# A change to a kernel

A Trainium2 kernel in raw Bass. Each change is traced through the code before it is run; then its result is given, and at the end why.

## The inputs

From the reference program:

~~~python
kernel_name = 'mk_vit_tower_cls_d1_tok_img768_r4_bedf93'
~~~

The reference program's inputs, by name, type and shape:

~~~text
x: float32 [32, 3, 112, 112]
cls_tok: float32 [1, 1, 192]
L0_tok_w0: float32 [12, 3, 3, 3]
L0_tok_s0: float32 [12]
L0_tok_b0: float32 [12]
L0_tok_wdw: float32 [588, 1, 3, 3]
L0_tok_sdw: float32 [588]
L0_tok_bdw: float32 [588]
L0_tok_wpw: float32 [588, 12, 1, 1]
L0_tok_spw: float32 [588]
L0_tok_bpw: float32 [588]
L0_tok_w1: float32 [48, 12, 4, 4]
L0_tok_s1: float32 [48]
L0_tok_b1: float32 [48]
L0_tok_w2: float32 [48, 48, 2, 2]
L0_tok_s2: float32 [48]
L0_tok_b2: float32 [48]
L0_tok_w3: float32 [192, 48, 2, 2]
L0_tok_s3: float32 [192]
L0_tok_b3: float32 [192]
L0_attn_w1: float32 [16, 3]
L0_attn_b1: float32 [16]
L0_attn_w2: float32 [16, 16]
L0_attn_b2: float32 [16]
L0_attn_w3: float32 [192, 16]
L0_attn_b3: float32 [192]
L0_attn_freq: float32 [16]
L0_attn_deltas_abs: float32 [192]
L0_attn_bias: float32 [192]
L0_ffn_ln1_g: float32 [192]
L0_ffn_ln1_b: float32 [192]
L0_ffn_qkv_w: float32 [576, 192]
L0_ffn_proj_w: float32 [192, 192]
L0_ffn_proj_b: float32 [192]
L0_ffn_ln2_g: float32 [192]
L0_ffn_ln2_b: float32 [192]
L0_ffn_gate_w: float32 [8, 192]
L0_ffn_gate_b: float32 [8]
L0_ffn_w1: float32 [8, 768, 192]
L0_ffn_b1: float32 [8, 768]
L0_ffn_w2: float32 [8, 192, 768]
L0_ffn_b2: float32 [8, 192]
~~~

## The kernel

This version passes the check below. Parts that the changes do not touch are left out, as marked.

~~~python
import numpy as np
import concourse.bass as bass
from concourse import mybir
from contextlib import ExitStack
F32 = mybir.dt.float32
F32R = mybir.dt.float32r
U32 = mybir.dt.uint32
ALU = mybir.AluOpType
ACT = mybir.ActivationFunctionType
AX = mybir.AxisListType
B = 32
CI, C1, C2, D = 3, 12, 48, 192
G = 7
RS = 16
HW = RS // 2
NT = 2 * G
KX = 3 * (HW + 4) * CI
MA = C1 * (HW + 2)
MI = C1 * HW
N = B * RS
WR = 4 * MI + 4
TOK = G * G + 1
P2 = 64
PR = P2 + TOK
PT = 2 * TOK
NP = B // 2
QP = 4
DC = D // 2
NH, HD = 12, 16
HH = NH // 2
HID, NE = 768, 8
FC = HID // 128
TT = B * TOK // 128 + 1
TP = TT * 128
LAST = B * TOK - (TT - 1) * 128
GROUPS = [(t[0] * 128, min(len(t) * 128, B * TOK - t[0] * 128), t) for t in (range(0, 4), range(4, 7), range(7, 10), range(10, TT))]
NG = len(GROUPS)
LEAD = 3
KL = 2 * TOK
EPS = 1e-5
MAGIC = 12582912.0
TWO_PI_HI = 6.28125
TWO_PI_LO = 2 * np.pi - 6.28125
PI_MAX = 3.1415925
PK = dict(w0=(0, MA), w1=(120, 4 * 96), w2=(504, 2 * C2), w3=(600, 2 * D), eye=(984, 128), v=(1112, 12), g=(1124, 2 * NE), gb=(1140, NE))
PKW = 1148
QK = dict(qkv=(0, 2 * 3 * D), pw=(1152, 2 * D), gate=(1536, 2 * NE), ln=(1552, 8), mask=(1560, HH),
          k3=(1566, 6), t=(1572, TOK), w3=(1622, D), f=(1814, 85))
QKW = 1899
HV = HD + 1
def tower(nc, xtiles, wreg, pack, qpack, rows, b2, ew1, ew2, cls, s3, b3, iota, kd, td, hd, rd, out):
    ctx = ExitStack()
    with ctx:
        def sb(name, shape, dt=F32):
            return ctx.enter_context(nc.sbuf_tensor(name, shape, dt))
        def sem(name):
            return ctx.enter_context(nc.semaphore(name))
# ... lines 58 to 64 left out
        nhalf = sb("nhalf", [PR, NP])
        junk = sb("junk", [1, 1])
        x1 = sb("x1", [PR, D])
        H = sb("H", [PR, NP, D])
# ... lines 69 to 76 left out
        with ExitStack() as now:
            T = now.enter_context(nc.sbuf_tensor("T", [PR, D, TOK], F32))
# ... lines 79 to 84 left out
        with ExitStack() as now:
            def early(name, shape, dt=F32):
                return now.enter_context(nc.sbuf_tensor(name, shape, dt))
# ... lines 88 to 92 left out
            A = early("A", [MA, G, B, RS + 2])
# ... lines 94 to 110 left out
        rs = sb("rs", [PR, NP])
        st2 = sb("st2", [PR, 12])
        mx = sb("mx", [PR, NH])
        ri = sb("ri", [PR, NH])
        xAh, xAl, xBs = (sb(n, [128, TP], F32R) for n in ("xAh", "xAl", "xBs"))
        with ExitStack() as now:
            def middle(name, shape):
                return now.enter_context(nc.sbuf_tensor(name, shape, F32))
            U = middle("U", [PR, D, NP])
            X1 = middle("X1", [PR, NP, D])
            z1 = middle("z1", [PR, D])
            xT = middle("xT", [DC, 2, PR])
            qT = middle("qT", [DC, 2, PR])
            kb = middle("kb", [DC, 2, HH, PR])
            V = middle("V", [PR, NP, NH, HV])
            Sc = middle("Sc", [PR, NH, TOK])
            Pb = middle("Pb", [PR, NH, PR])
            Pt = middle("Pt", [PR, NH, PR])
            o1 = middle("o1", [PR, D])
            oT = middle("oT", [DC, 2, PR])
            z2 = middle("z2", [PR, 256])
        hf = sb("hf", [128, 2, 512])
        hh, hl = sb("hh", [128, 2, FC, 512], F32R), sb("hl", [128, 2, FC, 512], F32R)
        ps = ctx.enter_context(nc.psum_tensor("ps", [128, 8, 512], F32))
        def pkc(name, r, a=0, b=None):
            o, w = PK[name]
            return pk[0:r, o + a:o + (w if b is None else b)]
        def qkc(name, a=0, b=None, r=96):
            o, w = QK[name]
            return qk[0:r, o + a:o + (w if b is None else b)]
# ... lines 141 to 157 left out
        s_pb0, s_ph2 = sem("s_pb0"), sem("s_ph2")
        s_va, s_rs, s_pow = sem("s_va"), sem("s_rs"), sem("s_pow")
        s_lc, s_lcv = sem("s_lc"), sem("s_lcv")
        s_z, s_zT, s_xT = sem("s_z"), sem("s_zT"), sem("s_xT")
        s_k, s_v, s_q, s_kb, s_V = (sem(n) for n in ("s_k", "s_v", "s_q", "s_kb", "s_V"))
        s_S, s_mx, s_sub, s_exp = (sem(n) for n in ("s_S", "s_mx", "s_sub", "s_exp"))
        s_PT, s_Pt, s_O, s_ri, s_o1, s_OT, s_oT = (sem(n) for n in ("s_PT", "s_Pt", "s_O", "s_ri", "s_o1", "s_OT", "s_oT"))
        s_pj, s_x1, s_st, s_R, s_z2, s_z2T, s_x2T = (sem(n) for n in
            ("s_pj", "s_x1", "s_st", "s_R", "s_z2", "s_z2T", "s_x2T"))
        s_rd, s_rl = sem("s_rd"), sem("s_rl")
# ... lines 168 to 173 left out
        def stages(i):
            return [not isinstance(i, int) or 0 <= i - j < NP for j in range(6)]
        def chunks_before(step):
            return (step[0] * (2 * NG) + step[1]) * FC
        def tiles_before(step):
            return (step[0] * 2 + step[1] // NG) * TT + GROUPS[step[1] % NG][2][0]
        def expert_of(step):
            return step[0] * 2 + step[1] // NG
        def is_one(step, last):
            return isinstance(step[0], int) and step[0] == 0 and step[1] <= last
# ... lines 184 to 186 left out
            def load_region(gy, it):
                r = it * G + gy
                sp.dma_start(xin[:, gy], xtiles[bass.ds(r, 1)].rearrange("o p (s n) -> (o p) s n", s=2)).then_inc(s_x[gy], 16)
                sp.dma_start(wr[:, gy], wreg[bass.ds(r, 1)].rearrange("o p n -> (o p) n")).then_inc(s_w[gy], 16)
            def store_tokens(it):
                sp.wait_ge(s_hs, it + 1)
                for g in range(G):
                    sp.dma_start(hd[:, bass.ds(it + 1 + g * G, 1), :],
                                 hs[32 * (g % 4):32 * (g % 4) + B, g // 4, :].rearrange("b (o c) -> b o c", o=1)
                                 ).then_inc(s_hd, 16)
# ... lines 197 to 210 left out
            def next_region(gy, it):
                sp.wait_ge(s_D, it * NT + 2 * gy + 2)
                load_region(gy, it + 1)
# ... lines 214 to 235 left out
            def load_expert(e):
                sp.dma_start(w1f[:, :, :], ew1[bass.ds(e, 1)].rearrange("o p (k n) -> (o p) k n", k=2)).then_inc(s_wf, 16)
                sp.dma_start(w2f[:, :], ew2[bass.ds(e, 1)].rearrange("o p n -> (o p) n")).then_inc(s_wf, 16)
# ... lines 239 to 265 left out
        def _(pe):
            mm = nc.tensor.matmul
            def conv0(k, it):
                t = it * NT + k
                gy, half = k % NT // 2, k % 2
                pe.wait_ge(s_xsp, t + 1)
                if k >= 2:
                    pe.wait_ge(s_A, t - 1)
                o = ps[0:MA, k % 2, 0:N]
                mm(o, w0h[:, :], xh[:, k % 2, :], start=True, stop=False)
                mm(o, w0l[:, :], xh[:, k % 2, :], start=False, stop=False)
                mm(o, w0h[:, :], xl[:, k % 2, :], start=False, stop=True).then_inc(s_conv0, 1)
# ... lines 278 to 316 left out
            def conv2(it):
                pe.wait_ge(s_E, (it + 1) * G)
                for half in range(2):
                    for dy in range(2):
                        last = mm(ps[64 * half:64 * half + C2, 7, 0:G * 64], pkc("w2", 96, dy * C2, dy * C2 + C2),
                                  Et[:, :, half].rearrange("p g b (o d) -> p g (b o) d", d=2)[:, :, :, dy],
                                  start=(dy == 0), stop=(dy == 1))
                last.then_inc(s_conv2, 1)
            def conv3(it):
                pe.wait_ge(s_F, it + 1)
                for g, n in ((0, 4), (1, 3)):
                    for dy in range(2):
                        last = mm(ps[0:32 * n, 7, g * D:(g + 1) * D],
                                  Ft[:, 4 * g:4 * g + n, :].rearrange("p g (b d) -> p (g b) d", d=2)[:, :, dy],
                                  pkc("w3", 112, dy * D, dy * D + D), start=(dy == 0), stop=(dy == 1))
                last.then_inc(s_conv3, 1)
# ... lines 333 to 349 left out
            def slot(k, it, more=4):
                if more > 3:
                    conv0(k + 3, it)
                if more > 2:
                    depthwise(k + 2, it)
                if more > 1:
                    pointwise(k + 1, it)
                conv1(k, it)
                if k == NT:
                    conv2(it)
                if k == NT + 1:
                    conv3(it)
# ... lines 362 to 385 left out
            def scores(i):
                pe.wait_ge(s_q, i + 1)
                pe.wait_ge(s_kb, i + 1)
                for p, m in ((0, P2), (1, TOK)):
                    for h in range(2):
                        last = mm(ps[p * P2:p * P2 + m, 3 + h, 0:HH * TOK], qT[:, h, p * P2:p * P2 + m],
                                  kb[:, h, :, p * P2:p * P2 + TOK], start=True, stop=True)
                last.then_inc(s_S, 1)
            def z_transpose(i):
                pe.wait_ge(s_z, i + 1)
                for h in range(2):
                    last = nc.tensor.transpose(ps[0:DC, 0, h * PR:(h + 1) * PR], z1[:, h * DC:(h + 1) * DC], eye)
                last.then_inc(s_zT, 1)
            def p_transpose(i):
                pe.wait_ge(s_exp, i + 1)
                for b in range(3):
                    for h in range(4):
                        last = nc.tensor.transpose(ps[0:PR, 5 + b, h * PR:(h + 1) * PR], Pb[:, b * 4 + h, :], eye)
                    last.then_inc(s_PT, 1)
            def o_transpose(i):
                pe.wait_ge(s_o1, i + 1)
                for h in range(2):
                    last = nc.tensor.transpose(ps[0:DC, 2, h * PR:(h + 1) * PR], o1[:, h * DC:(h + 1) * DC], eye)
                last.then_inc(s_OT, 1)
            def project(c, bank, at):
                for h in range(2):
                    last = mm(ps[0:DC, bank, at:at + PR], qkc("qkv", h * 3 * D + c * DC, h * 3 * D + (c + 1) * DC),
                              xT[:, h, :], start=(h == 0), stop=(h == 1))
                return last
            def project_k(i):
                pe.wait_ge(s_xT, i + 1)
                project(2, 1, 0)
                project(3, 1, PR).then_inc(s_k, 1)
            def project_qv(i):
                project(0, 2, 0)
                project(1, 2, PR)
                for h in range(2):
                    last = mm(ps[0:PR, 2, 256:256 + D], xT[:, h, :], qkc("qkv", h * 3 * D + 2 * D, (h + 1) * 3 * D),
                              start=(h == 0), stop=(h == 1))
                last.then_inc(s_v, 1)
            def project_out(i):
                for h in range(2):
                    mm(ps[0:PR, 0, 0:D], oT[:, h, :], qkc("pw", h * D, (h + 1) * D), start=(h == 0), stop=False)
                mm(ps[0:PR, 0, 0:D], row[0:1, D:D + PR], row[0:1, 0:D], start=False, stop=True).then_inc(s_pj, 1)
            def attend(i):
                pe.wait_ge(s_V, i + 1)
                pe.wait_ge(s_Pt, 3 * i + 3)
                for h in range(NH):
                    last = mm(ps[0:PR, 5, h * HV:(h + 1) * HV], Pt[:, h, :],
                              V[:, bass.ds(i, 1), h, :].rearrange("p o d -> p (o d)"), start=True, stop=True)
                last.then_inc(s_O, 1)
            def z2_transpose(i):
                pe.wait_ge(s_z2, i + 1)
                for h in range(2):
                    last = nc.tensor.transpose(ps[:, 1, h * PR:(h + 1) * PR], z2[:, h * 128:(h + 1) * 128], eye)
                last.then_inc(s_z2T, 1)
            def tile(i):
                a, b, c, d, e, f = stages(i)
                if c:
                    if d:
                        pe.wait_ge(s_o1, i - 2)
                    p_transpose(i - 2)
                if a:
                    if e:
                        pe.wait_ge(s_x1, i - 3)
                    z_transpose(i)
                if b:
                    scores(i - 1)
                if d:
                    if b:
                        pe.wait_ge(s_V, i)
                    o_transpose(i - 3)
                if c:
                    attend(i - 2)
                if a:
                    if not isinstance(i, int) or i >= 5:
                        pe.wait_ge(s_x2T, i - 4)
                    project_k(i)
                if d:
                    pe.wait_ge(s_oT, i - 2)
                if a:
                    project_qv(i)
                if d:
                    if not a and e:
                        pe.wait_ge(s_x1, i - 3)
                    project_out(i - 3)
                if e:
                    if a:
                        pe.wait_ge(s_kb, i + 1)
                    elif i >= 5:
                        pe.wait_ge(s_x2T, i - 4)
                    z2_transpose(i - 4)
            for i in range(5):
                tile(i)
            with pe.Fori(2, NP // 2 - 1) as j:
                tile(j * 2 + 1)
                tile(j * 2 + 2)
            def gate(tiles):
                pe.wait_ge(s_sub, NP)
                for i in tiles:
                    pe.wait_ge(s_x2T, min(-(-(i + 1) * 128 // PT), NP))
                    o = ps[:, 4, i * NE:(i + 1) * NE]
                    mm(o, xA[:, i * 128:(i + 1) * 128], pkc("g", 128, 0, NE), start=True, stop=False)
                    last = mm(o, xB[0:D - 128, i * 128:(i + 1) * 128], pkc("g", D - 128, NE, 2 * NE), start=False, stop=True)
                return last
            for i in range(NP - 1, NP + 4):
                tile(i)
                if i >= NP + 1:
                    gate(range((i - NP - 1) * 3, (i - NP) * 3))
            gate(range(9, TT)).then_inc(s_lg, 1)
# ... lines 496 to 537 left out
            def experts(ep, last):
                for s in range(2 * NG):
                    if not (last and s + 1 == 2 * NG):
                        layer1((ep, s + 1))
                    layer2((ep, s))
# ... lines 543 to 547 left out
        def _(act):
            fn = nc.scalar.activation
            def gelu_conv0(k, it):
                half = k % 2
                act.wait_ge(s_conv0, it * NT + k + 1)
                for o in (Ah[:, k % 2], A[:, k % G]):
                    last = fn(o[:, :, 1:1 + RS], ps[0:MA, k % 2, 0:N].rearrange("p (b r) -> p b r", b=B), ACT.Gelu,
                              scale=pkc("v", MA, 2 * half, 2 * half + 1), bias=pkc("v", MA, 2 * half + 1, 2 * half + 2))
                last.then_inc(s_A, 1)
            def gelu_dw(k, it):
                gy = k % NT // 2
                act.wait_ge(s_dw, it * NT + k + 1)
                for o in (Bh, Bt):
                    last = fn(o[:, k % 2, :], ps[0:MI, 2 + k % 2, 0:N], ACT.Gelu, scale=wr[0:MI, gy, 4 * MI:4 * MI + 1],
                              bias=wr[0:MI, gy, 4 * MI + 1:4 * MI + 2])
                last.then_inc(s_B, 1)
            def gelu_region(k, it):
                gy = k % NT // 2
                act.wait_ge(s_C, it * NT + k + 1)
                fn(Dt[:, k % 2], Ct[:, k % 2, :].rearrange("p (b r) -> p b r", b=B), ACT.Gelu,
                   bias=wr[0:MI, gy, 4 * MI + 3:4 * MI + 4]).then_inc(s_D, 1)
            def gelu_conv1(gy, it):
                act.wait_ge(s_conv1, it * G + gy + 1)
                fn(Et[:, gy % G], ps[0:96, 5 + gy % G % 2, 0:256].rearrange("p (s b o) -> p s b o", s=2, b=B), ACT.Gelu,
                   scale=pkc("v", 96, 4, 5), bias=pkc("v", 96, 5, 6)).then_inc(s_E, 1)
            def gelu_conv2(it):
                act.wait_ge(s_conv2, it + 1)
                for half in range(2):
                    p = slice(64 * half, 64 * half + C2)
                    last = fn(Ft[p, :, :], ps[p, 7, 0:G * 64].rearrange("p (g n) -> p g n", g=G), ACT.Gelu,
                              scale=pk[p, PK["v"][0] + 6:PK["v"][0] + 7], bias=pk[p, PK["v"][0] + 7:PK["v"][0] + 8])
                last.then_inc(s_F, 1)
# ... lines 580 to 591 left out
            def slot(k, it, more=4):
                if k % 2 == 0 and k >= 2:
                    gelu_conv1(k // 2 - 1, it)
                if k == NT + 1:
                    gelu_conv2(it)
                if more > 3:
                    gelu_conv0(k + 3, it)
                gelu_region(k, it)
                if more > 2:
                    gelu_dw(k + 2, it)
# ... lines 602 to 607 left out
                slot(k, G - 1, NT - k)
            gelu_conv1(G - 1, G - 1)
            gelu_conv2(G - 1)
            act.wait_ge(s_pb0, 2)
            def xT_copy(i):
                act.wait_ge(s_zT, i + 1)
                for h in range(2):
                    last = fn(xT[:, h, :], ps[0:DC, 0, h * PR:(h + 1) * PR], ACT.Identity,
                              scale=qkc("ln", h, h + 1), bias=qkc("ln", 2 + h, 3 + h))
                last.then_inc(s_xT, 1)
            def pt_copy(i):
                for b in range(3):
                    act.wait_ge(s_PT, 3 * i + b + 1)
                    fn(Pt[:, b * 4:b * 4 + 4, :], ps[0:PR, 5 + b, 0:4 * PR].rearrange("p (h n) -> p h n", h=4),
                       ACT.Copy).then_inc(s_Pt, 1)
            def oT_copy(i):
                act.wait_ge(s_OT, i + 1)
                fn(oT[:, :, :], ps[0:DC, 2, 0:2 * PR].rearrange("p (h n) -> p h n", h=2), ACT.Copy).then_inc(s_oT, 1)
            def q_copy(i):
                act.wait_ge(s_v, i + 1)
                fn(qT[:, :, :], ps[0:DC, 2, 0:2 * PR].rearrange("p (h n) -> p h n", h=2), ACT.Copy).then_inc(s_q, 1)
            def v_copy(i):
                fn(V[:, bass.ds(i, 1), :, 0:HD].rearrange("p o h d -> p (o h) d"),
                   ps[0:PR, 2, 256:256 + D].rearrange("p (h d) -> p h d", h=NH), ACT.Copy).then_inc(s_V, 1)
            def exps(i):
                act.wait_ge(s_sub, i + 1)
                for p in range(2):
                    r = slice(p * P2, p * P2 + TOK)
                    last = fn(Pb[r, :, r], Sc[r, :, :], ACT.Exp, scale=HD ** -0.5)
                last.then_inc(s_exp, 1)
            def x2T_copy(i):
                act.wait_ge(s_z2T, i + 1)
                for h, (x, first) in enumerate(((xA, xAh), (xB, xBs))):
                    src = ps[:, 1, h * PR:h * PR + 2 * P2].rearrange("p (q t) -> p q t", q=2)[:, :, 0:TOK]
                    for o in (x, first):
                        last = fn(o[:, bass.ds(i * PT, PT)].rearrange("p (q t) -> p q t", q=2), src, ACT.Identity,
                                  scale=pkc("v", 128, 8 + h, 9 + h), bias=pkc("v", 128, 10 + h, 11 + h))
                last.then_inc(s_x2T, 1)
            def tile(i):
                a, b, c, d, e, f = stages(i)
                if c:
                    pt_copy(i - 2)
                if a:
                    xT_copy(i)
                if f:
                    x2T_copy(i - 5)
                if d:
                    oT_copy(i - 3)
                if b:
                    exps(i - 1)
                if a:
                    q_copy(i)
                    v_copy(i)
            for i in range(5):
                tile(i)
            with act.Fori(2, NP // 2 - 1) as j:
                tile(j * 2 + 1)
                tile(j * 2 + 2)
            for i in range(NP - 1, NP + 5):
                tile(i)
            act.wait_ge(s_d21, 1)
            fn(sc[:, :, 1], sc[:, :, 0], ACT.Exp).then_inc(s_cwe, 1)
            def hidden(step):
                nt = GROUPS[step[1] % NG][1]
                e = step[1] // NG
                for c in range(FC):
                    n = chunks_before(step) + c
                    act.wait_ge(s_l1, n + 1)
                    if c == 0 and not is_one(step, 1):
                        back = len(GROUPS[(step[1] - 1) % NG][2])
                        act.wait_ge(s_l2, tiles_before(step) - back)
                    if not (is_one(step, 0) and c < 2):
                        act.wait_ge(s_lo, n - 1)
                    for o in (hh[:, step[1] % 2, c, 0:nt], hf[:, c % 2, 0:nt]):
                        last = fn(o, ps[:, (step[1] * FC + c) % 4, 0:nt], ACT.Gelu, bias=b1s[:, e, c:c + 1])
                    last.then_inc(s_h, 1)
            def experts(ep):
                for s in range(2 * NG):
                    hidden((ep, s))
# ... lines 687 to 690 left out
        def _(pool):
# ... lines 692 to 694 left out
            def split_weights(gy, it):
                pool.wait_ge(s_w[gy], (it + 1) * 16)
                gp.tensor_tensor(junk[:, :], nhalf[0:1, 0:1], nhalf[0:1, 0:1], ALU.add)
                gp.tensor_copy(wh[:, gy, :], wr[:, gy, 0:4 * MI]).then_inc(s_ph, 1)
                pool.wait_ge(s_ph, it * G + gy + 1)
                gp.tensor_tensor(wl[:, gy, :], wr[:, gy, 0:4 * MI], wh[:, gy, :].bitcast(F32), ALU.subtract).then_inc(s_ws, 1)
# ... lines 701 to 709 left out
            with pool.Fori(2, G) as it:
                for gy in range(G):
                    split_weights(gy, it)
            pool.wait_ge(s_td, 16 * TOK)
            for p in range(2):
                pool.dma_start(T[p * P2:p * P2 + TOK, :, :], td).then_inc(s_T, 16)
            pool.wait_ge(s_hs, G)
            gp.memset(V[:, :, :, HD:HV], 1.0)
            gp.memset(Pb[:, :, :], 0.0).then_inc(s_pb0, 1)
            pool.wait_ge(s_pb0, 1)
            gp.memset(Pb[P2 // 2:P2, :, 0:1], 1.0).then_inc(s_pb0, 1)
            pool.wait_ge(s_pb0, 2)
            def split_expert(e, half):
                gp.tensor_tensor(junk[:, :], nhalf[0:1, 0:1], nhalf[0:1, 0:1], ALU.add)
                k = 3 * e
                gp.tensor_copy(w1h[:, half], w1f[:, :, :]).then_inc(s_ph2, 1)
                gp.tensor_copy(b1s[:, half, :], w2f[:, FC * D:FC * D + FC]).then_inc(s_ph2, 1)
                gp.tensor_copy(w2s[:, half, :, 0], w2f[:, 0:FC * D].rearrange("p (c n) -> p c n", c=FC)).then_inc(s_ph2, 1)
                pool.wait_ge(s_ph2, k + 3)
                gp.tensor_tensor(w1l[:, half], w1f[:, :, :], w1h[:, half].bitcast(F32), ALU.subtract).then_inc(s_w1s, 1)
                gp.tensor_tensor(w2s[:, half, :, 1], w2f[:, 0:FC * D].rearrange("p (c n) -> p c n", c=FC),
                                  w2s[:, half, :, 0].bitcast(F32), ALU.subtract).then_inc(s_w2s, 1)
            def power(pairs, n):
                pool.wait_ge(s_va, n)
                gp.tensor_tensor(rs[:, pairs], va[:, pairs], nhalf[:, pairs], ALU.pow).then_inc(s_rs, 1)
            for h in range(2):
                power(slice(h * NP // 2, (h + 1) * NP // 2), h + 1)
            for e in range(2):
                pool.wait_ge(s_wf, 32 * (e + 1))
                split_expert(e, e)
            for q in range(NP // QP):
                for n in range(2):
                    power(slice(q * QP, (q + 1) * QP), 3 + 2 * q + n)
            with pool.Fori(0, NP) as i:
                pool.wait_ge(s_st, 3 * i + 3)
                nc.gpsimd.tensor_tensor(st2[:, 9:10], st2[:, 8:9], nhalf[:, 0:1], ALU.pow).then_inc(s_pow, 1)
                pool.wait_ge(s_x1, i + 1)
                nc.gpsimd.tensor_tensor(H[:, bass.ds(i, 1), :], H[:, bass.ds(i, 1), :],
                                        x1[:, :].unsqueeze(1), ALU.add).then_inc(s_R, 1)
            with pool.Fori(1, NE // 2) as ep:
                for half in range(2):
                    e = ep * 2 + half
                    pool.wait_ge(s_wf, (e + 1) * 32)
                    pool.wait_ge(s_l2, (e - 1) * TT)
                    split_expert(e, half)
        @block.vector
        def _(dve):
            ve = nc.vector
            chain = [0, 0]
            def link(ins):
                chain[1] += 1
                ins.then_inc(s_ch, 1)
                dve.wait_ge(s_ch, chain[0] + chain[1])
# ... lines 763 to 775 left out
            def mark(ins):
                done[0] += 1
                ins.then_inc(s_fdve, 1)
                dve.wait_ge(s_fdve, done[0])
# ... lines 780 to 789 left out
            def split_input(k, it):
                gy, half = k % NT // 2, k % 2
                t = it * NT + k
                if half == 0:
                    dve.wait_ge(s_x[gy], (it + k // NT + 1) * 16)
                if k >= 2:
                    dve.wait_ge(s_conv0, t - 1)
                link(ve.tensor_copy(xh[:, k % 2, :], xin[:, gy, half, :]))
                ve.tensor_tensor(xl[:, k % 2, :], xin[:, gy, half, :], xh[:, k % 2, :].bitcast(F32), ALU.subtract
                                 ).then_inc(s_xsp, 1)
            def split_conv0(k, it):
                dve.wait_ge(s_A, it * NT + k + 1)
                ve.tensor_tensor(Al[:, k % 2, :, 1:1 + RS], A[:, k % G, :, 1:1 + RS], Ah[:, k % 2, :, 1:1 + RS].bitcast(F32),
                                 ALU.subtract).then_inc(s_Al, 1)
            def split_dw(k, it):
                dve.wait_ge(s_B, it * NT + k + 1)
                ve.tensor_tensor(Bl[:, k % 2, :], Bt[:, k % 2, :], Bh[:, k % 2, :].bitcast(F32), ALU.subtract).then_inc(s_Bl, 1)
            def add_input(k, it):
                dve.wait_ge(s_pw, it * NT + k + 1)
                gy = k % NT // 2
                ve.scalar_tensor_tensor(Ct[:, k % 2, :].rearrange("p (b r) -> p b r", b=B),
                                        ps[0:MI, 4, 0:N].rearrange("p (b r) -> p b r", b=B),
                                        wr[0:MI, gy, 4 * MI + 2:4 * MI + 3], A[0:MI, k % G, :, 1:1 + RS],
                                        ALU.mult, ALU.add).then_inc(s_C, 1)
            def tokens(it):
                dve.wait_ge(s_conv3, it + 1)
                for g, n in ((0, 128), (1, 96)):
                    last = ve.tensor_tensor(hs[0:n, g, :], ps[0:n, 7, g * D:(g + 1) * D], s3bc[0:n, :], ALU.mult)
                link(last)
                for g, n in ((0, 128), (1, 96)):
                    last = ve.tensor_tensor(hs[0:n, g, :], hs[0:n, g, :], b3bc[0:n, :], ALU.add)
                last.then_inc(s_hs, 1)
# ... lines 822 to 841 left out
            def slot(k, it, more=5):
                if k == NT + 2:
                    tokens(it)
                if more > 1:
                    split_dw(k + 1, it)
                if more > 4:
                    split_input(k + 4, it)
                if more > 3:
                    split_conv0(k + 3, it)
                if more > 1:
                    add_input(k + 1, it)
# ... lines 853 to 867 left out
            def variances(x, pairs):
                for i in pairs:
                    last = ve.bn_stats(st[:, i, :], x[:, i, :])
                link(last)
                for i in pairs:
                    last = ve.bn_aggr(mv[:, i, :], st[:, i, :])
                link(last)
                r = slice(pairs[0], pairs[-1] + 1)
                ve.tensor_scalar(va[:, r], mv[:, r, 1], EPS, None, ALU.add).then_inc(s_va, 1)
# ... lines 877 to 894 left out
            def norms(q):
                pairs = range(q * QP, (q + 1) * QP)
                variances(H, pairs)
                dve.wait_ge(s_rs, 3 + 2 * q)
                for i in pairs:
                    last = ve.tensor_scalar(X1[:, i, :], H[:, i, :], mv[:, i, 0:1], rs[:, i:i + 1], ALU.subtract, ALU.mult)
                link(last)
                variances(X1, pairs)
                dve.wait_ge(s_rs, 4 + 2 * q)
            def z_norm(i):
                if not (isinstance(i, int) and i == 0):
                    dve.wait_ge(s_zT, i)
                ve.tensor_scalar(z1[:, :].unsqueeze(1), X1[:, bass.ds(i, 1), :],
                                 mv[:, bass.ds(i, 1), 0:1].rearrange("p o n -> p (o n)"),
                                 rs[:, bass.ds(i, 1)], ALU.subtract, ALU.mult).then_inc(s_z, 1)
            def softmax_top(i):
                dve.wait_ge(s_S, i + 1)
                S = ps[0:PR, 3:5, 0:HH * TOK].rearrange("p h (k m) -> p h k m", k=HH)
                m = mx[:, :].rearrange("p (h k) -> p h k", h=2)
                ve.tensor_reduce(m, S, AX.X, ALU.max).then_inc(s_mx, 1)
                dve.wait_ge(s_mx, i + 1)
                if not (isinstance(i, int) and i == 0):
                    dve.wait_ge(s_exp, i)
                for h in range(2):
                    last = ve.tensor_tensor(Sc[:, h * HH:(h + 1) * HH, :], S[:, h],
                                            m[:, h].unsqueeze(2).to_broadcast([PR, HH, TOK]), ALU.subtract)
                last.then_inc(s_sub, 1)
            def k_blocks(i):
                dve.wait_ge(s_k, i + 1)
                for h in range(2):
                    last = ve.tensor_tensor(kb[:, h], ps[0:DC, 1, h * PR:(h + 1) * PR].unsqueeze(1).to_broadcast([DC, HH, PR]),
                                            qkc("mask").unsqueeze(2).to_broadcast([DC, HH, PR]), ALU.mult)
                last.then_inc(s_kb, 1)
            def o_norm(i):
                dve.wait_ge(s_O, i + 1)
                o = ps[0:PR, 5, 0:NH * HV].rearrange("p (h d) -> p h d", h=NH)
                ve.reciprocal(ri[:, :].unsqueeze(2), o[:, :, HD:HV]).then_inc(s_ri, 1)
                dve.wait_ge(s_ri, i + 1)
                if not (isinstance(i, int) and i == 0):
                    dve.wait_ge(s_OT, i)
                ve.tensor_tensor(o1[:, :].rearrange("p (h d) -> p h d", h=NH), o[:, :, 0:HD],
                                 ri[:, :].unsqueeze(2).to_broadcast([PR, NH, HD]), ALU.mult).then_inc(s_o1, 1)
            def add_attention(i):
                dve.wait_ge(s_pj, i + 1)
                if not (isinstance(i, int) and i == 0):
                    dve.wait_ge(s_R, i)
                    dve.wait_ge(s_z2, i)
                ve.tensor_tensor(x1[:, :].unsqueeze(1), ps[0:PR, 0, 0:D].unsqueeze(1), X1[:, bass.ds(i, 1), :],
                                 ALU.add).then_inc(s_x1, 1)
                dve.wait_ge(s_x1, i + 1)
                ve.bn_stats(st2[:, 0:6], x1[:, :]).then_inc(s_st, 1)
                dve.wait_ge(s_st, 3 * i + 1)
                ve.memset(st2[:, 10:11], 0.0)
                ve.bn_aggr(st2[:, 6:8], st2[:, 0:6]).then_inc(s_st, 1)
                dve.wait_ge(s_st, 3 * i + 2)
                ve.tensor_scalar(st2[:, 8:9], st2[:, 7:8], EPS, None, ALU.add).then_inc(s_st, 1)
                dve.wait_ge(s_pow, i + 1)
                if not (isinstance(i, int) and i == 0):
                    dve.wait_ge(s_z2T, i)
                ve.tensor_scalar(z2[:, D:256], x1[:, 128:D], st2[:, 6:7], st2[:, 9:10], ALU.subtract, ALU.mult)
                ve.tensor_scalar(z2[:, 0:D], x1[:, :], st2[:, 6:7], st2[:, 9:10], ALU.subtract, ALU.mult).then_inc(s_z2, 1)
            def tile(i):
                a, b, c, d, e, f = stages(i)
                if e:
                    add_attention(i - 4)
                if b:
                    softmax_top(i - 1)
                if a and not (isinstance(i, int) and i + 1 == NP):
                    z_norm(i + 1)
                if c:
                    o_norm(i - 2)
                if a:
                    k_blocks(i)
            norms(0)
            z_norm(0)
            for i in range(5):
                tile(i)
                if i + 1 < NP // QP:
                    norms(i + 1)
            with dve.Fori(2, NP // 2 - 1) as j:
                tile(j * 2 + 1)
                tile(j * 2 + 2)
            def split_group(g):
                t0, nt, _ = GROUPS[g]
                dve.wait_ge(s_x2T, min(-(-(t0 + nt) // PT), NP))
                t = slice(t0, t0 + nt)
                ve.tensor_tensor(xAl[:, t], xA[:, t], xAh[:, t].bitcast(F32), ALU.subtract)
                ve.tensor_tensor(xBs[D - 128:, t], xB[D - 128:, t], xBs[D - 128:, t].bitcast(F32), ALU.subtract
                                 ).then_inc(s_xs, 1)
            for i in range(NP - 1, NP + 4):
                tile(i)
                if i >= NP:
                    split_group(i - NP)
            def hidden_low(step, chunks=range(FC)):
                nt = GROUPS[step[1] % NG][1]
                for c in chunks:
                    dve.wait_ge(s_h, chunks_before(step) + c + 1)
                    h = step[1] % 2
                    ve.tensor_tensor(hl[:, h, c, 0:nt], hf[:, c % 2, 0:nt], hh[:, h, c, 0:nt].bitcast(F32), ALU.subtract
                                     ).then_inc(s_lo, 1)
# ... lines 995 to 1024 left out
            ve.scalar_tensor_tensor(b2s[:, :, :], b2s[:, :, :].bitcast(F32), pkc("eye", 128, 1, 2), b2x[:, :, :],
                                    ALU.mult, ALU.subtract).then_inc(s_b2s, 1)
# ... lines 1027 to 1043 left out
            def experts(ep, last):
                for s in range(2 * NG):
                    if not (last and s + 1 == 2 * NG):
                        hidden_low((ep, (s + 1)))
                    if is_one((ep, s), 0):
                        dve.wait_ge(s_cw, 1)
                        dve.wait_ge(s_rl, 32)
                    add_outputs((ep, s))
# ... lines 1052 to 1055 left out
def lay_out(a):
# ... lines 1057 to 1070 left out
    def rowof(j, c):
        return c * HW + j - 1 if 1 <= j <= HW else MI + (C1 if j else 0) + c
# ... lines 1073 to 1118 left out
    for k, name in enumerate(("ln2_g", "ln2_b")):
        g = np.asarray(a[m + name])
        pack[:, v + 8 + 2 * k] = g[0:128]
        pack[:, v + 9 + 2 * k] = np.tile(g[128:], 2)
# ... lines 1123 to 1127 left out
    def put(name, v, at=0):
        v = np.asarray(v)
        o = QK[name][0] + at
        qp[0:v.shape[0], o:o + v.shape[1]] = v
# ... lines 1132 to 1142 left out
    put("t", np.tile(pos, (DC, 1)))
# ... lines 1144 to 1154 left out
    ew1 = np.concatenate([w1t[:, 0:128], np.tile(w1t[:, 128:], (1, 2, 1))], axis=2)
# ... lines 1156 to 1158 left out
    return dict(xh=xh, wreg=wreg, pack=pack, qpack=qp, rows=rows, b2=np.asarray(a[m + "b2"]).reshape(1, NE, D), ew1=ew1, ew2=ew2,
                cls=np.asarray(a["cls_tok"]).reshape(1, 1, D), s3=np.asarray(a[t + "s3"]).reshape(1, D),
                b3=np.asarray(a[t + "b3"]).reshape(1, D), iota=np.tile(np.arange(NE, dtype=f), (128, 1)))
def kernel(**inputs):
# ... lines 1163 to 1166 left out
    for name, v in lay_out(inputs).items():
        v = np.ascontiguousarray(v)
        arrays["in_" + name] = v
        args.append(nc.dram_tensor("in_" + name, v.shape, mybir.dt.from_np(v.dtype), kind="ExternalInput").ap())
    for name, shape in (("kd", (D, KL)), ("td", (TOK, D, TOK)), ("hd", (B, TOK, D)), ("rd", (B, TOK, D))):
        args.append(nc.dram_tensor(name, shape, F32, kind="Internal").ap())
    args.append(nc.dram_tensor("out", (B, TOK, D), F32, kind="ExternalOutput").ap())
# ... lines 1174 to 1176 left out
~~~

## The check

Each version is built for the chip and then run in the instruction-level simulator with its race detector on. The run must end, and the outputs must be finite and agree with the reference within bounds. A version can fail by a data race, a semaphore race, a deadlock, NaN or inf, wrong values, a read of memory that it has not written, or a refusal by the build. The simulator fills memory that was never written with NaN and refuses most reads of bytes that still belong to an earlier tile.

## Change 1, to the kernel above

~~~diff
--- before.py
+++ after.py
@@ -47,7 +47,7 @@
 QK = dict(qkv=(0, 2 * 3 * D), pw=(1152, 2 * D), gate=(1536, 2 * NE), ln=(1552, 8), mask=(1560, HH),
           k3=(1566, 6), t=(1572, TOK), w3=(1622, D), f=(1814, 85))
 QKW = 1899
-HV = HD + 1
+VS = DC + HD
 def tower(nc, xtiles, wreg, pack, qpack, rows, b2, ew1, ew2, cls, s3, b3, iota, kd, td, hd, rd, out):
     ctx = ExitStack()
     with ctx:
@@ -111,6 +111,7 @@
         rs = sb("rs", [PR, NP])
         st2 = sb("st2", [PR, 12])
         mx = sb("mx", [PR, NH])
+        sm = sb("sm", [PR, NH])
         ri = sb("ri", [PR, NH])
         xAh, xAl, xBs = (sb(n, [128, TP], F32R) for n in ("xAh", "xAl", "xBs"))
         with ExitStack() as now:
@@ -122,12 +123,11 @@
             xT = middle("xT", [DC, 2, PR])
             qT = middle("qT", [DC, 2, PR])
             kb = middle("kb", [DC, 2, HH, PR])
-            V = middle("V", [PR, NP, NH, HV])
+            V = middle("V", [PR, 2, 2, HH * VS])
             Sc = middle("Sc", [PR, NH, TOK])
             Pb = middle("Pb", [PR, NH, PR])
             Pt = middle("Pt", [PR, NH, PR])
-            o1 = middle("o1", [PR, D])
-            oT = middle("oT", [DC, 2, PR])
+            oT = middle("oT", [DC, 2, 2, PR])
             z2 = middle("z2", [PR, 256])
         hf = sb("hf", [128, 2, 512])
         hh, hl = sb("hh", [128, 2, FC, 512], F32R), sb("hl", [128, 2, FC, 512], F32R)
@@ -161,7 +161,8 @@
         s_z, s_zT, s_xT = sem("s_z"), sem("s_zT"), sem("s_xT")
         s_k, s_v, s_q, s_kb, s_V = (sem(n) for n in ("s_k", "s_v", "s_q", "s_kb", "s_V"))
         s_S, s_mx, s_sub, s_exp = (sem(n) for n in ("s_S", "s_mx", "s_sub", "s_exp"))
-        s_PT, s_Pt, s_O, s_ri, s_o1, s_OT, s_oT = (sem(n) for n in ("s_PT", "s_Pt", "s_O", "s_ri", "s_o1", "s_OT", "s_oT"))
+        s_PT, s_Pt, s_O, s_oT = (sem(n) for n in ("s_PT", "s_Pt", "s_O", "s_oT"))
+        s_sum, s_ri, s_P0, s_P1 = (sem(n) for n in ("s_sum", "s_ri", "s_P0", "s_P1"))
         s_pj, s_x1, s_st, s_R, s_z2, s_z2T, s_x2T = (sem(n) for n in
             ("s_pj", "s_x1", "s_st", "s_R", "s_z2", "s_z2T", "s_x2T"))
         s_rd, s_rl = sem("s_rd"), sem("s_rl")
@@ -397,16 +398,12 @@
                     last = nc.tensor.transpose(ps[0:DC, 0, h * PR:(h + 1) * PR], z1[:, h * DC:(h + 1) * DC], eye)
                 last.then_inc(s_zT, 1)
             def p_transpose(i):
-                pe.wait_ge(s_exp, i + 1)
+                pe.wait_ge(s_P0, i + 1)
+                pe.wait_ge(s_P1, i + 1)
                 for b in range(3):
                     for h in range(4):
                         last = nc.tensor.transpose(ps[0:PR, 5 + b, h * PR:(h + 1) * PR], Pb[:, b * 4 + h, :], eye)
                     last.then_inc(s_PT, 1)
-            def o_transpose(i):
-                pe.wait_ge(s_o1, i + 1)
-                for h in range(2):
-                    last = nc.tensor.transpose(ps[0:DC, 2, h * PR:(h + 1) * PR], o1[:, h * DC:(h + 1) * DC], eye)
-                last.then_inc(s_OT, 1)
             def project(c, bank, at):
                 for h in range(2):
                     last = mm(ps[0:DC, bank, at:at + PR], qkc("qkv", h * 3 * D + c * DC, h * 3 * D + (c + 1) * DC),
@@ -423,63 +420,61 @@
                     last = mm(ps[0:PR, 2, 256:256 + D], xT[:, h, :], qkc("qkv", h * 3 * D + 2 * D, (h + 1) * 3 * D),
                               start=(h == 0), stop=(h == 1))
                 last.then_inc(s_v, 1)
-            def project_out(i):
+            def project_out(i, par):
                 for h in range(2):
-                    mm(ps[0:PR, 0, 0:D], oT[:, h, :], qkc("pw", h * D, (h + 1) * D), start=(h == 0), stop=False)
+                    mm(ps[0:PR, 0, 0:D], oT[:, par, h, :], qkc("pw", h * D, (h + 1) * D), start=(h == 0), stop=False)
                 mm(ps[0:PR, 0, 0:D], row[0:1, D:D + PR], row[0:1, 0:D], start=False, stop=True).then_inc(s_pj, 1)
-            def attend(i):
+            def attend(i, par):
                 pe.wait_ge(s_V, i + 1)
                 pe.wait_ge(s_Pt, 3 * i + 3)
-                for h in range(NH):
-                    last = mm(ps[0:PR, 5, h * HV:(h + 1) * HV], Pt[:, h, :],
-                              V[:, bass.ds(i, 1), h, :].rearrange("p o d -> p (o d)"), start=True, stop=True)
+                for h in range(2):
+                    for k in range(HH):
+                        last = mm(ps[0:DC, 2, h * PR:(h + 1) * PR], V[:, par, h, k * DC:(k + 1) * DC], Pt[:, h * HH + k, :],
+                                  start=(k == 0), stop=(k == HH - 1))
                 last.then_inc(s_O, 1)
             def z2_transpose(i):
                 pe.wait_ge(s_z2, i + 1)
                 for h in range(2):
                     last = nc.tensor.transpose(ps[:, 1, h * PR:(h + 1) * PR], z2[:, h * 128:(h + 1) * 128], eye)
                 last.then_inc(s_z2T, 1)
-            def tile(i):
+            def tile(i, par):
                 a, b, c, d, e, f = stages(i)
-                if c:
-                    if d:
-                        pe.wait_ge(s_o1, i - 2)
-                    p_transpose(i - 2)
                 if a:
                     if e:
                         pe.wait_ge(s_x1, i - 3)
                     z_transpose(i)
                 if b:
                     scores(i - 1)
-                if d:
+                if c:
+                    p_transpose(i - 2)
+                if a:
+                    if f:
+                        pe.wait_ge(s_x2T, i - 4)
+                    project_k(i)
+                if c:
                     if b:
                         pe.wait_ge(s_V, i)
-                    o_transpose(i - 3)
-                if c:
-                    attend(i - 2)
-                if a:
-                    if not isinstance(i, int) or i >= 5:
-                        pe.wait_ge(s_x2T, i - 4)
-                    project_k(i)
-                if d:
-                    pe.wait_ge(s_oT, i - 2)
-                if a:
-                    project_qv(i)
+                    attend(i - 2, par)
                 if d:
                     if not a and e:
                         pe.wait_ge(s_x1, i - 3)
-                    project_out(i - 3)
+                    pe.wait_ge(s_oT, i - 2)
+                    project_out(i - 3, 1 - par)
+                if a:
+                    if c:
+                        pe.wait_ge(s_oT, i - 1)
+                    project_qv(i)
                 if e:
                     if a:
                         pe.wait_ge(s_kb, i + 1)
-                    elif i >= 5:
+                    elif f:
                         pe.wait_ge(s_x2T, i - 4)
                     z2_transpose(i - 4)
             for i in range(5):
-                tile(i)
+                tile(i, i % 2)
             with pe.Fori(2, NP // 2 - 1) as j:
-                tile(j * 2 + 1)
-                tile(j * 2 + 2)
+                tile(j * 2 + 1, 1)
+                tile(j * 2 + 2, 0)
             def gate(tiles):
                 pe.wait_ge(s_sub, NP)
                 for i in tiles:
@@ -489,7 +484,7 @@
                     last = mm(o, xB[0:D - 128, i * 128:(i + 1) * 128], pkc("g", D - 128, NE, 2 * NE), start=False, stop=True)
                 return last
             for i in range(NP - 1, NP + 4):
-                tile(i)
+                tile(i, i % 2)
                 if i >= NP + 1:
                     gate(range((i - NP - 1) * 3, (i - NP) * 3))
             gate(range(9, TT)).then_inc(s_lg, 1)
@@ -608,7 +603,7 @@
                 slot(k, G - 1, NT - k)
             gelu_conv1(G - 1, G - 1)
             gelu_conv2(G - 1)
-            act.wait_ge(s_pb0, 2)
+            act.wait_ge(s_pb0, 1)
             def xT_copy(i):
                 act.wait_ge(s_zT, i + 1)
                 for h in range(2):
@@ -620,21 +615,18 @@
                     act.wait_ge(s_PT, 3 * i + b + 1)
                     fn(Pt[:, b * 4:b * 4 + 4, :], ps[0:PR, 5 + b, 0:4 * PR].rearrange("p (h n) -> p h n", h=4),
                        ACT.Copy).then_inc(s_Pt, 1)
-            def oT_copy(i):
-                act.wait_ge(s_OT, i + 1)
-                fn(oT[:, :, :], ps[0:DC, 2, 0:2 * PR].rearrange("p (h n) -> p h n", h=2), ACT.Copy).then_inc(s_oT, 1)
+            def oT_copy(i, par):
+                act.wait_ge(s_O, i + 1)
+                fn(oT[:, par], ps[0:DC, 2, 0:2 * PR].rearrange("p (h n) -> p h n", h=2), ACT.Copy).then_inc(s_oT, 1)
             def q_copy(i):
                 act.wait_ge(s_v, i + 1)
                 fn(qT[:, :, :], ps[0:DC, 2, 0:2 * PR].rearrange("p (h n) -> p h n", h=2), ACT.Copy).then_inc(s_q, 1)
-            def v_copy(i):
-                fn(V[:, bass.ds(i, 1), :, 0:HD].rearrange("p o h d -> p (o h) d"),
-                   ps[0:PR, 2, 256:256 + D].rearrange("p (h d) -> p h d", h=NH), ACT.Copy).then_inc(s_V, 1)
+            def v_copy(i, par):
+                fn(V[:, par].rearrange("p h (k w) -> p h k w", w=VS)[:, :, :, 0:HD],
+                   ps[0:PR, 2, 256:256 + D].rearrange("p (h k d) -> p h k d", h=2, k=HH), ACT.Copy).then_inc(s_V, 1)
             def exps(i):
                 act.wait_ge(s_sub, i + 1)
-                for p in range(2):
-                    r = slice(p * P2, p * P2 + TOK)
-                    last = fn(Pb[r, :, r], Sc[r, :, :], ACT.Exp, scale=HD ** -0.5)
-                last.then_inc(s_exp, 1)
+                fn(Sc[:, :, :], Sc[:, :, :], ACT.Exp, scale=HD ** -0.5).then_inc(s_exp, 1)
             def x2T_copy(i):
                 act.wait_ge(s_z2T, i + 1)
                 for h, (x, first) in enumerate(((xA, xAh), (xB, xBs))):
@@ -643,28 +635,28 @@
                         last = fn(o[:, bass.ds(i * PT, PT)].rearrange("p (q t) -> p q t", q=2), src, ACT.Identity,
                                   scale=pkc("v", 128, 8 + h, 9 + h), bias=pkc("v", 128, 10 + h, 11 + h))
                 last.then_inc(s_x2T, 1)
-            def tile(i):
+            def tile(i, par):
                 a, b, c, d, e, f = stages(i)
-                if c:
-                    pt_copy(i - 2)
                 if a:
                     xT_copy(i)
                 if f:
                     x2T_copy(i - 5)
-                if d:
-                    oT_copy(i - 3)
+                if c:
+                    pt_copy(i - 2)
                 if b:
                     exps(i - 1)
+                if c:
+                    oT_copy(i - 2, par)
                 if a:
                     q_copy(i)
-                    v_copy(i)
+                    v_copy(i, par)
             for i in range(5):
-                tile(i)
+                tile(i, i % 2)
             with act.Fori(2, NP // 2 - 1) as j:
-                tile(j * 2 + 1)
-                tile(j * 2 + 2)
+                tile(j * 2 + 1, 1)
+                tile(j * 2 + 2, 0)
             for i in range(NP - 1, NP + 5):
-                tile(i)
+                tile(i, i % 2)
             act.wait_ge(s_d21, 1)
             fn(sc[:, :, 1], sc[:, :, 0], ACT.Exp).then_inc(s_cwe, 1)
             def hidden(step):
@@ -714,11 +706,8 @@
             for p in range(2):
                 pool.dma_start(T[p * P2:p * P2 + TOK, :, :], td).then_inc(s_T, 16)
             pool.wait_ge(s_hs, G)
-            gp.memset(V[:, :, :, HD:HV], 1.0)
+            gp.memset(V[:, :, :, :], 0.0)
             gp.memset(Pb[:, :, :], 0.0).then_inc(s_pb0, 1)
-            pool.wait_ge(s_pb0, 1)
-            gp.memset(Pb[P2 // 2:P2, :, 0:1], 1.0).then_inc(s_pb0, 1)
-            pool.wait_ge(s_pb0, 2)
             def split_expert(e, half):
                 gp.tensor_tensor(junk[:, :], nhalf[0:1, 0:1], nhalf[0:1, 0:1], ALU.add)
                 k = 3 * e
@@ -737,15 +726,41 @@
             for e in range(2):
                 pool.wait_ge(s_wf, 32 * (e + 1))
                 split_expert(e, e)
-            for q in range(NP // QP):
+            def probabilities(i):
+                pool.wait_ge(s_ri, i + 1)
+                if not (isinstance(i, int) and i == 0):
+                    pool.wait_ge(s_PT, 3 * i)
+                gp.tensor_tensor(Pb[P2:PR, :, P2:PR], Sc[P2:PR, :, :], ri[P2:PR, :].unsqueeze(2).to_broadcast([TOK, NH, TOK]),
+                                 ALU.mult).then_inc(s_P1, 1)
+            def finish(i):
+                pool.wait_ge(s_st, 3 * i + 3)
+                gp.tensor_tensor(st2[:, 9:10], st2[:, 8:9], nhalf[:, 0:1], ALU.pow).then_inc(s_pow, 1)
+                pool.wait_ge(s_x1, i + 1)
+                gp.tensor_tensor(H[:, bass.ds(i, 1), :], H[:, bass.ds(i, 1), :], x1[:, :].unsqueeze(1), ALU.add
+                                 ).then_inc(s_R, 1)
+            def tile(i):
+                _, b, _, d, e, _ = stages(i)
+                if b:
+                    if e:
+                        pool.wait_ge(s_R, i - 3)
+                    probabilities(i - 1)
+                    pool.wait_ge(s_P1, i)
+                if d:
+                    finish(i - 3)
+            def powers(q):
                 for n in range(2):
                     power(slice(q * QP, (q + 1) * QP), 3 + 2 * q + n)
-            with pool.Fori(0, NP) as i:
-                pool.wait_ge(s_st, 3 * i + 3)
-                nc.gpsimd.tensor_tensor(st2[:, 9:10], st2[:, 8:9], nhalf[:, 0:1], ALU.pow).then_inc(s_pow, 1)
-                pool.wait_ge(s_x1, i + 1)
-                nc.gpsimd.tensor_tensor(H[:, bass.ds(i, 1), :], H[:, bass.ds(i, 1), :],
-                                        x1[:, :].unsqueeze(1), ALU.add).then_inc(s_R, 1)
+                pool.wait_ge(s_rs, 4 + 2 * q)
+            powers(0)
+            for i in range(5):
+                tile(i)
+                if i + 1 < NP // QP:
+                    powers(i + 1)
+            with pool.Fori(2, NP // 2 - 1) as j:
+                tile(j * 2 + 1)
+                tile(j * 2 + 2)
+            for i in range(NP - 1, NP + 3):
+                tile(i)
             with pool.Fori(1, NE // 2) as ep:
                 for half in range(2):
                     e = ep * 2 + half
@@ -914,7 +929,8 @@
                 ve.tensor_reduce(m, S, AX.X, ALU.max).then_inc(s_mx, 1)
                 dve.wait_ge(s_mx, i + 1)
                 if not (isinstance(i, int) and i == 0):
-                    dve.wait_ge(s_exp, i)
+                    dve.wait_ge(s_P0, i)
+                    dve.wait_ge(s_P1, i)
                 for h in range(2):
                     last = ve.tensor_tensor(Sc[:, h * HH:(h + 1) * HH, :], S[:, h],
                                             m[:, h].unsqueeze(2).to_broadcast([PR, HH, TOK]), ALU.subtract)
@@ -925,15 +941,16 @@
                     last = ve.tensor_tensor(kb[:, h], ps[0:DC, 1, h * PR:(h + 1) * PR].unsqueeze(1).to_broadcast([DC, HH, PR]),
                                             qkc("mask").unsqueeze(2).to_broadcast([DC, HH, PR]), ALU.mult)
                 last.then_inc(s_kb, 1)
-            def o_norm(i):
-                dve.wait_ge(s_O, i + 1)
-                o = ps[0:PR, 5, 0:NH * HV].rearrange("p (h d) -> p h d", h=NH)
-                ve.reciprocal(ri[:, :].unsqueeze(2), o[:, :, HD:HV]).then_inc(s_ri, 1)
+            def probabilities(i):
+                dve.wait_ge(s_exp, i + 1)
+                ve.tensor_reduce(sm[:, :], Sc[:, :, :], AX.X, ALU.add).then_inc(s_sum, 1)
+                dve.wait_ge(s_sum, i + 1)
+                ve.reciprocal(ri[:, :], sm[:, :]).then_inc(s_ri, 1)
                 dve.wait_ge(s_ri, i + 1)
                 if not (isinstance(i, int) and i == 0):
-                    dve.wait_ge(s_OT, i)
-                ve.tensor_tensor(o1[:, :].rearrange("p (h d) -> p h d", h=NH), o[:, :, 0:HD],
-                                 ri[:, :].unsqueeze(2).to_broadcast([PR, NH, HD]), ALU.mult).then_inc(s_o1, 1)
+                    dve.wait_ge(s_PT, 3 * i)
+                ve.tensor_tensor(Pb[0:TOK, :, 0:TOK], Sc[0:TOK, :, :], ri[0:TOK, :].unsqueeze(2).to_broadcast([TOK, NH, TOK]),
+                                 ALU.mult).then_inc(s_P0, 1)
             def add_attention(i):
                 dve.wait_ge(s_pj, i + 1)
                 if not (isinstance(i, int) and i == 0):
@@ -953,27 +970,27 @@
                     dve.wait_ge(s_z2T, i)
                 ve.tensor_scalar(z2[:, D:256], x1[:, 128:D], st2[:, 6:7], st2[:, 9:10], ALU.subtract, ALU.mult)
                 ve.tensor_scalar(z2[:, 0:D], x1[:, :], st2[:, 6:7], st2[:, 9:10], ALU.subtract, ALU.mult).then_inc(s_z2, 1)
-            def tile(i):
+            def tile(i, par):
                 a, b, c, d, e, f = stages(i)
-                if e:
-                    add_attention(i - 4)
                 if b:
                     softmax_top(i - 1)
+                if a:
+                    k_blocks(i)
+                if b:
+                    probabilities(i - 1)
                 if a and not (isinstance(i, int) and i + 1 == NP):
                     z_norm(i + 1)
-                if c:
-                    o_norm(i - 2)
-                if a:
-                    k_blocks(i)
+                if d:
+                    add_attention(i - 3)
             norms(0)
             z_norm(0)
             for i in range(5):
-                tile(i)
+                tile(i, i % 2)
                 if i + 1 < NP // QP:
                     norms(i + 1)
             with dve.Fori(2, NP // 2 - 1) as j:
-                tile(j * 2 + 1)
-                tile(j * 2 + 2)
+                tile(j * 2 + 1, 1)
+                tile(j * 2 + 2, 0)
             def split_group(g):
                 t0, nt, _ = GROUPS[g]
                 dve.wait_ge(s_x2T, min(-(-(t0 + nt) // PT), NP))
@@ -982,7 +999,7 @@
                 ve.tensor_tensor(xBs[D - 128:, t], xB[D - 128:, t], xBs[D - 128:, t].bitcast(F32), ALU.subtract
                                  ).then_inc(s_xs, 1)
             for i in range(NP - 1, NP + 4):
-                tile(i)
+                tile(i, i % 2)
                 if i >= NP:
                     split_group(i - NP)
             def hidden_low(step, chunks=range(FC)):
~~~

### Trace

1. Hunks in order.
 - `HV` becomes `VS = DC + HD` = 112.
 - `sm` [114,12] is added. `V` becomes [114,2,2,672], `o1` goes, `oT` gains a parity dim.
 - `s_o1` and `s_OT` go; `s_sum`, `s_P0`, `s_P1` come.
 - PE: `p_transpose` waits on `s_P0`/`s_P1`; `o_transpose` goes; `attend` writes bank 2 transposed; `tile` is reordered.
 - ACT: `s_pb0` threshold 1; `oT_copy` waits `s_O`; `v_copy` uses parity; `exps` works in place on `Sc`.
 - Pool: memsets change; `probabilities`, `finish` and `tile` are added, with `powers` interleaved.
 - DVE: `softmax_top` waits `s_P0`/`s_P1`; `o_norm` becomes `probabilities`; `add_attention` runs at i-3.

2. Space per partition. `V` goes from 13056 to 10752 B, `o1` frees 768, `oT` grows 912, `sm` adds 48. The middle region shrinks by 2160 B. Middle totals 59584 B against 53248 for `hf`+`hh`+`hl`, so the peak falls there.

3. Does the padded `V` give the right product? Head k is written at k*112..k*112+15. `attend` reads k*96..k*96+95, where that head sits at offset 16k (0, 16, ..., 80). The previous head ends at offset 16k-96, at most -16; the next starts at 16k+112. Every other column is zero from `gp.memset(V[:, :, :, :], 0.0)`. Six accumulating matmuls therefore put head k in rows 16k..16k+15 of [96,114], which is the layout `project_out` needs as lhsT. K=114, M=96, N=114 are legal, and 672 = 6*112, so the last slice ends at 576. Group h=0 stops before h=1 starts, so the bank-wide bit clear harms no open group.

4. Normalisation. Scores cover rows 0..63 and 64..113, so all 114 rows of `Sc` are written. Subtracting the max gives exp ≤ 1 and a sum ≥ 1, so the reciprocal is finite, rows 50..63 included. `Pb` is written at [0:50,0:50] and [64:114,64:114]; the rest stays zero. The removed 1.0 column only protected the old denominator; rows 50..63 of the output now become zero, and `x1` there is still finite.

5. Are the memsets ordered before use? `V` is cleared, then `Pb`, whose increment makes `s_pb0` 1. ACT waits for 1 before any tile, so `v_copy` follows. DVE writes `Pb` after `s_exp`, hence after ACT's wait; Pool's write follows `s_ri`, hence the same chain. Each Q7 core takes instructions in order, and completion needs all eight cores, so the second memset's completion covers the first.

6. Bank 2 in tile i. The PE does `attend(i-2)` after `pe.wait_ge(s_V, i)`, meaning `q_copy(i-1)` and `v_copy(i-1)` are done (ACT is strict FIFO). `project_qv(i)` follows `pe.wait_ge(s_oT, i - 1)`, so `oT_copy(i-2)` has read. At i=1 neither wait exists; but `project_k(1)` waits `s_xT` 2, and `xT_copy(1)` follows `v_copy(0)` on ACT. At i=17 `b` is false; `attend(15)` itself waits `s_V` 16, the final copy. No bank conflict here.

7. Other banks.
 - Bank 0: `project_out(i-3)` follows `s_xT` i+1, and the next `z_transpose` waits `s_x1` i-2. In the tail, i=16, the wait is `s_x1` 13, so `add_attention(12)` has read.
 - Bank 1: `project_k(i)` waits `s_x2T` i-4 from i=5; `z2_transpose(i-4)` waits `s_kb` i+1.
 - Banks 3 and 4: `scores(i-1)` waits `s_kb` i, and `k_blocks(i-1)` follows `softmax_top(i-2)` on DVE. The gate waits `s_sub` 16.
 - Banks 5 to 7: `attend(i-3)` already waited for all three `pt_copy` pieces.

8. Can a parity slot be overwritten early? `v_copy(i)` waits `s_v` i+1, issued after `attend(i-2)`, the reader of the same slot. `oT_copy(i-2)` waits `s_O` i-1; `project_out(i-4)`, which read that slot, ran in PE tile i-1. The Trainium skill states matmuls complete in program order. In tile 18, par=0, `project_out(15, 1)` reads what tile 17 wrote with par 1. The Fori tiles 5..14 pass 1 for odd and 0 for even.

9. `Sc`, `Pb`, `ri`, `sm`, `kb`. `softmax_top(i)` waits `s_P0` and `s_P1` i before overwriting `Sc`, so both readers are done; that also frees `ri`. `Pb` is rewritten by both engines only after `s_PT` 3i. DVE chains sum, reciprocal and multiply with `s_sum` and `s_ri`, which the skill requires since DRAIN does not protect a same-engine read. `k_blocks(i)` follows `softmax_top(i-1)`, which waited `s_S` i, so `scores(i-1)` has read `kb`. Pool operands are SBUF only, and both inputs of each engine's multiply start on the same partition, 0 or 64.

10. Does start-up deadlock? Pool: `powers(0)`, tile 0 empty, `powers(1)`, `probabilities(0)`, `powers(2)`, `probabilities(1)`, `powers(3)`, and so on. DVE: `norms(0)`, tile 0, `norms(1)`, tile 1 with `probabilities(0)`, `norms(2)`, and so on: the same order. Counts: two early powers, then `s_rs` 4 after `powers(0)`, 10 after `powers(3)`, matching 4+2q. In tile 3 Pool does `probabilities(2)` then `finish(0)`; DVE does `probabilities(2)` before `add_attention(0)` waits `s_pow` 1.

11. A middle tile, i=8.
 - PE waits `s_x1` 5 (DVE tile 7), `s_P0`/`s_P1` 7 (tile 7), `s_x2T` 4 (ACT tile 8, before `pt_copy`), `s_Pt` 21, `s_oT` 6 (ACT tile 7), `s_oT` 7, `s_kb` 9, `s_z2` 5 (DVE tile 7).
 - `oT_copy(6)` sits behind `exps(7)`, which needs `s_sub` 8, which needs `scores(7)`, earlier on PE.
 - DVE `add_attention(5)` waits `s_pj` 6 (PE tile 8), `s_R` 5 (Pool tile 7), `s_pow` 6 (Pool tile 8 after `s_ri` 8), `s_z2T` 5 (PE tile 8, needing `s_z2` 5).

 Every edge goes backwards; no cycle.

12. The tail. DVE tiles to 19 cover `add_attention(15)` at 18; Pool ends at 18 with `finish(15)`; PE 19 does `z2_transpose(15)`; ACT 20 does `x2T_copy(15)`. `split_group(2)` at 18 needs 13 copies, and the last comes in ACT tile 17 before `pt_copy(15)`. Group 3 at 19 needs 16, after `add_attention(15)`. The gate at 19 needs 12, available from ACT tile 16.

13. The lines of layer1 and part of the allocations are left out; the printed lines give no conflict with them. The riskiest new access is `attend` sharing bank 2 with the q and v projections, closed by `pe.wait_ge(s_V, i)` and `pe.wait_ge(s_oT, i - 1)`. No fault was found; the forecast is a pass.

Verdict before the run: it passes the check (chance of passing: 85 in 100).

### Result

The version passed the check.

## Why change 1 passed

A near version failed with a data race:

~~~text
RaceCondition: Serialization hazard (Pool instruction with Q7 core 0 reading SBUF partitions 64-79 then Pool instruction with Q7 core 4 reading SBUF partitions 64-79): the earlier instruction is Pool instruction #226 and engine Pool is only synchronized with Pool instructions through #225 when the current instruction issues; two Q7 cores both reading, or both writing, the same 16 SBUF partitions at the same time can corrupt data and hang the Pool engine (seen on trn2 hardware). Make the Pool engine wait for the earlier instruction's completion before it issues the current one.
Earlier instruction:
[cut]
~~~

From that version to this one:

~~~diff
--- before.py
+++ after.py
@@ -740,7 +740,10 @@
                                  ).then_inc(s_R, 1)
             def tile(i):
-                _, b, _, d, _, _ = stages(i)
+                _, b, _, d, e, _ = stages(i)
                 if b:
+                    if e:
+                        pool.wait_ge(s_R, i - 3)
                     probabilities(i - 1)
+                    pool.wait_ge(s_P1, i)
                 if d:
                     finish(i - 3)
@@ -748,4 +751,5 @@
                 for n in range(2):
                     power(slice(q * QP, (q + 1) * QP), 3 + 2 * q + n)
+                pool.wait_ge(s_rs, 4 + 2 * q)
             powers(0)
             for i in range(5):
~~~

Pool now runs instructions with different start partitions. `Sc[P2:PR, :, :]` starts at 64, so Q7 core 0 serves 64–79. The instructions in `finish` and `power` start at 0, so core 4 serves 64–79.

The message gives the deciding rule: two cores must not both read, or both write, the same 16 partitions unless Pool waits for the earlier instruction. The Trainium skill's GPSIMD page adds that consecutive Pool instructions are no barrier between cores.

In the near version, core 0 read 64–79 and then core 4 did. That fits `probabilities` followed by a start-0 instruction, likely the next `power` or the first instruction of `finish`; the message's print does not name the pair. In this version `pool.wait_ge(s_P1, i)` follows `probabilities(i - 1)`, whose increment makes `s_P1` equal i.

In the reverse order, `finish(i - 4)` of the previous tile leaves `s_R` at i-3. `pool.wait_ge(s_R, i - 3)` waits for that before `probabilities(i - 1)`. DVE had waited only for `s_R` i-4 by then, so `s_ri` alone would not order the pair. A version lacking only that wait was not run.

The trace in hindsight. The forecast rested mainly on steps 6 to 12, whose bank, parity and semaphore counts stand when recounted.

The real risk was missed. Step 9 compared start partitions, 0 or 64, only within one instruction, never between neighbouring Pool instructions. Step 11 left out Pool's waits on semaphores that Pool itself increments: at i=8 they are `s_R` 5 and `s_P1` 8. Step 13 named bank 2 as the riskiest place instead.

Step 13 also relied on there being no conflict with left-out lines, layer1 and some allocations. The pass settles that doubt for the simulator only; no chip run is shown.

To carry over. When a change puts Pool compute instructions with different start partitions next to each other, map each one's Q7 cores from its own start. Then check for a completion wait between them in both orders, even where both only read.
